# A change to a kernel

A Trainium2 kernel in Tile for eight cores. Each change is traced through the code before it is run; then its result is given, and at the end why.

## The inputs

From the reference program:

~~~python
kernel_name = 'mk_seq_preln_d2_jaxref_r8_4c7b14'
~~~

The reference program's inputs, by name, type and shape, before any split over the cores:

~~~text
L0_attn_z: bfloat16 [4, 1024, 128]
L0_attn_W_qkv: bfloat16 [384, 128]
L0_ffn_w_gate: bfloat16 [352, 128]
L0_ffn_w_up: bfloat16 [352, 128]
L0_ffn_w_down: bfloat16 [128, 352]
L1_attn_w_qkv: bfloat16 [384, 128]
L1_attn_w_out: bfloat16 [128, 128]
L1_attn_b_out: bfloat16 [128]
L1_ffn_router_w: bfloat16 [128, 8]
L1_ffn_w1: bfloat16 [8, 128, 512]
L1_ffn_w2: bfloat16 [8, 512, 128]
L1_ffn_bias: bfloat16 [1, 1, 128]
~~~

## The kernel

This version passes the check below. Parts that the changes do not touch are left out, as marked.

~~~python
import ml_dtypes
import numpy as np
import concourse.bass as bass
import concourse.tile as tile
from concourse import mybir
F32 = mybir.dt.float32
BF = mybir.dt.bfloat16
I32 = mybir.dt.int32
U32 = mybir.dt.uint32
AF = mybir.ActivationFunctionType
OP = mybir.AluOpType
AX = mybir.AxisListType
NPBF = ml_dtypes.bfloat16
SCALE = float(1.0 / np.sqrt(np.float32(8.0)))
EPS = 1e-5
SAFE = 72.0
GROUPS = [list(range(8))]
def input_shard_spec():
    return {"L0_attn_z": (("core_a", "core_b"), None, None)}
def _consts():
    ident = np.eye(128, dtype=np.float32)
    padp = np.zeros((128, 4, 144), np.float32)
# ... lines 23 to 39 left out
    io8 = np.tile(np.arange(8, dtype=np.float32)[None], (128, 1))
    big = np.concatenate([padp.reshape(128, 576), e8, blk], axis=1).astype(NPBF)
    small = np.concatenate([np.ones((128, 1)), gmask, jmask, ones, io8], axis=1).astype(np.float32)
    return ident.astype(NPBF), big, small
def _rot_tables():
    i = np.arange(4, dtype=np.float32)
    theta = (np.float32(10000.0) ** (np.float32(-2.0) * (i - np.float32(1.0)) / np.float32(8))).astype(np.float32)
    m = np.arange(1024, dtype=np.float32)
    ang = (m[:, None] * theta).astype(np.float32)
    c = np.cos(ang).astype(np.float32)
    s = np.sin(ang).astype(np.float32)
    rows = (np.arange(128) % 8) // 2
    cf = c[:, rows].T
    sf = s[:, rows].T
    out = np.zeros((2, 128, 2, 2, 512), np.float32)
    for par in range(2):
        for r in range(2):
            pr = par if r == 0 else 1 - par
            out[par, :, r, 0] = cf[:, pr::2]
            out[par, :, r, 1] = sf[:, pr::2]
    return out.astype(NPBF)
def _masks():
    k = np.arange(128)[:, None]
    q = np.arange(128)[None]
    big = np.float32(3.3e38)
    out = np.zeros((2, 128, 2, 128), np.float32)
    for par in range(2):
        out[par, :, 0] = np.where(k <= q, big, 0)
        out[par, :, 1] = np.where(k < q, big, 0) if par == 0 else np.where(k <= q, big, 0)
    return out.astype(NPBF)
def _rank_mats():
    k = np.arange(128)[:, None]
    q = np.arange(128)[None]
    strict = (k < q).astype(np.float32)
    incl = (k <= q).astype(np.float32)
    one = np.ones((128, 128), np.float32)
    out = np.zeros((8, 128, 3, 8, 128), np.float32)
    for c in range(8):
        for r in range(8):
            if r // 2 < c // 2:
                out[c, :, 0, r] = one
            if r // 2 == c // 2:
                out[c, :, 1, r] = one
                if r == c:
                    out[c, :, 2, r] = strict
                else:
                    out[c, :, 2, r] = strict if c % 2 == 0 else incl
    return out.astype(NPBF)
def kernel(tc: tile.TileContext, ins: dict, outs: list) -> None:
    nc = tc.nc
    PE, DVE, ACT, POOL, SP = nc.tensor, nc.vector, nc.scalar, nc.gpsimd, nc.sync
# ... lines 91 to 99 left out
    with ExitStack() as es:
        cp = es.enter_context(tc.tile_pool(name="cp", bufs=1))
        wk = es.enter_context(tc.tile_pool(name="wk", bufs=2))
        ep = es.enter_context(tc.tile_pool(name="ep", bufs=6))
        pp = es.enter_context(tc.tile_pool(name="pp", bufs=1, space=bass.MemoryType.PSUM))
        def ps_sc(name):
            return pp.tile([128, 2, 512], F32, tag="sc", bufs=3, name=name)
        def ps_av(name):
            return pp.tile([128, 512], F32, tag="av", bufs=1, name=name)
        def ps_ms(name):
            return pp.tile([128, 512], F32, tag="ms", bufs=1, name=name)
        ACT.preload_act_table_set("exp_and_others")
        z = ins["L0_attn_z"]
        x_all = cp.tile([128, 2, 4, 128], BF, name="x_all")
        zv = z[0].rearrange("(n p r) d -> r p n d", p=128, r=2)
        ident = cp.tile([128, 128], BF, name="ident")
        big = cp.tile([128, big_np.shape[1]], BF, name="big")
        small = cp.tile([128, small_np.shape[1]], F32, name="small")
        w0 = cp.tile([128, 3, 128], BF, name="w0")
        for h in range(2):
            for r in range(2):
                SP.dma_start(out=x_all[:, r, 2 * h : 2 * h + 2], in_=zv[r][:, 2 * h : 2 * h + 2])
        ACT.dma_start(out=ident[:], in_=ident_d[:, :])
        ACT.dma_start(out=w0[:], in_=ins["L0_attn_W_qkv"].rearrange("(c p) d -> p c d", p=128))
        SP.dma_start(out=small[:], in_=small_d[:, :])
        ACT.dma_start(out=big[:], in_=big_d[:, :])
        ident = ident[:]
        padp = big[:, 0:576].rearrange("p (g c) -> p g c", g=4)
        e8 = big[:, 576:608]
        blk16 = big[:, 608:624]
        allone = small[:, 0:1]
        gmask = small[:, 1:9]
# ... lines 132 to 136 left out
        partner = (pid_pe + 1 - par_pe * 2).with_bounds(min_val=0, max_val=7)
        pid_sp = SP.partition_id()
        par_sp = pid_sp % 2
        wq_p = cp.tile([128, 4, 128], BF, name="wq_p")
        wk_p = cp.tile([128, 4, 128], BF, name="wk_p")
        mhalf = cp.tile([128, 4], F32, name="mhalf")
        e_t = cp.tile([128, 16], F32, name="e_t")
        vp0 = cp.tile([128, 2, 4, 16, 32], BF, name="vp0")
        negm = cp.tile([128, 4, 512], BF, name="negm")
        def ln_stats(blocks):
            nb = len(blocks)
            st = wk.tile([128, nb, 6], F32, tag=f"st{nb}", name="st")
            mv = wk.tile([128, nb, 2], F32, tag=f"mv{nb}", name="mv")
            rs = wk.tile([128, 2, nb], F32, tag=f"rs{nb}", name="rs")
            for i, b in enumerate(blocks):
                DVE.bn_stats(out=st[:, i, :], in_=b)
            for i in range(nb):
                DVE.bn_aggr(out=mv[:, i, :], in_=st[:, i, :])
            POOL.tensor_scalar(out=rs[:, 0, :], in0=mv[:, :, 1], scalar1=EPS, scalar2=None, op0=OP.add)
            POOL.tensor_tensor(out=rs[:, 1, :], in0=rs[:, 0, :], in1=mhalf[:, 0:nb], op=OP.pow)
            return mv, rs
        def ln_apply(o, x, mv, rs, i):
            DVE.tensor_scalar(
                out=o, in0=x, scalar1=mv[:, i, 0:1], scalar2=rs[:, 1, i : i + 1], op0=OP.subtract, op1=OP.mult
            )
        def fp4(x, o, cols, tag, eng=DVE):
            nbk = cols // 16
            am = wk.tile([128, 2, nbk], F32, tag=tag + "am", name="am")
            s, inv = am[:, 0, :], am[:, 1, :]
            xb = x.rearrange("p (b k) -> p b k", k=16)
            DVE.tensor_reduce(out=s, in_=xb, axis=AX.X, op=OP.max, apply_absolute_value=True)
            DVE.tensor_scalar(out=s, in0=s, scalar1=1.0 / 6.0, scalar2=1e-12, op0=OP.mult, op1=OP.max)
            DVE.reciprocal(out=inv, in_=s)
            DVE.tensor_scalar(out=inv, in0=inv, scalar1=1.0 - 2.0**-22, scalar2=None, op0=OP.mult)
            v = wk.tile([128, cols], F32, tag=tag + "v", name="fv")
            m = wk.tile([128, cols], F32, tag=tag + "m", name="fm")
# ... lines 173 to 186 left out
        z0 = cp.tile([128, 2, 4, 128], BF, name="z0")
        zT = cp.tile([128, 2, 512], BF, name="zT")
        k0 = [cp.tile([128, 2, 512], BF, tag=f"k_{g}", name=f"k0_{g}") for g in range(4)]
        q0 = [cp.tile([128, 2, 512], BF, tag=f"q_{g}", name=f"q0_{g}") for g in range(4)]
        wq_c = cp.tile([128, 128], BF, name="wq_c")
        wk_c = cp.tile([128, 128], BF, name="wk_c")
        wv_c = cp.tile([128, 128], BF, name="wv_c")
        def fill_w0():
# ... lines 195 to 206 left out
            ACT.copy(out=h8(wk_c), in_=wc_v[:, 1])
        def q_proj(gs, lo, hi, shift, alloc=ps_ms):
            qp = alloc("qp")
            w = hi - lo
# ... lines 211 to 231 left out
        def q_late():
            qp = ps_sc("qp")
            for g in range(1, 4):
                o = qp[:, g // 3, (g % 2 == 0) * 256 : (g % 2 == 0) * 256 + 256]
                PE.matmul(o, lhsT=wq_p[:, g, :], rhs=zT[:, bass.ds(par_pe, 1), 256:512], start=True, stop=False)
                PE.matmul(o, lhsT=ident, rhs=negm[:, g, 256:512], start=False, stop=True)
            for g in range(1, 4):
                o = qp[:, g // 3, (g % 2 == 0) * 256 : (g % 2 == 0) * 256 + 256]
                for jp in range(2):
                    DVE.tensor_scalar(
                        out=q0[g][:, jp, 256:512], in0=o, scalar1=jmask[:, jp : jp + 1], scalar2=None, op0=OP.mult
                    )
        def k_proj(g, h, eng):
            lo, hi = h * 256, (h + 1) * 256
            kp = ps_ms("kp")
            for r in range(2):
                PE.matmul(
                    kp[:, r * 256 : (r + 1) * 256], lhsT=wk_p[:, g, :], rhs=zT[:, r, lo:hi], start=True, stop=True
                )
            kv = kp[:].rearrange("p (r c) -> p r c", r=2)
            if eng is ACT:
                ACT.activation(out=k0[g][:, :, lo:hi], in_=kv, func=AF.Identity, bias=onescol)
            else:
                return DVE.tensor_scalar(out=k0[g][:, :, lo:hi], in0=kv, scalar1=onescol, scalar2=None, op0=OP.add)
# ... lines 256 to 272 left out
        bnd = cp.tile([16, 8], F32, name="bnd")
        flagi = cp.tile([1, 1], I32, name="flagi")
        sqs = [None] * 3
        def score_squares(i):
            b = ps_ms("bk")
            if i < 2:
                PE.matmul(b[:], lhsT=wk_c[:], rhs=zT[:, i, :], start=True, stop=True)
            else:
                PE.matmul(b[:], lhsT=wq_c[:], rhs=zT[:, bass.ds(par_pe, 1), :], start=True, stop=True)
            sqs[i] = wk.tile([128, 512], BF, tag="sq", bufs=3, name="sq")
            DVE.tensor_copy(out=sqs[i][:], in_=b[:])
            return POOL.tensor_tensor(out=sqs[i][:], in0=sqs[i][:], in1=sqs[i][:], op=OP.mult)
        def score_norms(i):
            nk = ps_ms("nk")
            PE.matmul(nk[0:16, :], lhsT=blk16, rhs=sqs[i][:], start=True, stop=True)
            DVE.tensor_reduce(out=bnd[:, i : i + 1], in_=nk[0:16, :], axis=AX.X, op=OP.max)
        def score_flag():
            DVE.tensor_tensor(out=bnd[:, 3:4], in0=bnd[:, 0:1], in1=bnd[:, 1:2], op=OP.max)
            DVE.tensor_tensor(out=bnd[:, 4:5], in0=bnd[:, 3:4], in1=bnd[:, 2:3], op=OP.mult)
            DVE.tensor_scalar(
                out=bnd[:, 5:6], in0=bnd[:, 4:5], scalar1=(SAFE / SCALE) ** 2, scalar2=None, op0=OP.is_gt
            )
            bs = ps_ms("bs")
            PE.matmul(bs[0:1, 0:1], lhsT=bnd[:, 5:6], rhs=allone[0:16, :], start=True, stop=True)
            return DVE.tensor_copy(out=flagi[:], in_=bs[0:1, 0:1])
        def find_max():
            for g in range(4):
                q_proj([g], 0, 512, False)
                mx = wk.tile([128, 4, 128], BF, tag="mx_f", bufs=1, name="mx_f")
                DVE.memset(mx[:], 0.0)
                for n in range(4):
                    for j in range(4):
# ... lines 305 to 316 left out
                        )
                    ft = ps_ms("ft")
                    PE.matmul(ft[:, 0:128], lhsT=mx[:, n, :], rhs=ident, start=True, stop=True)
                    DVE.tensor_copy(out=negm[:, g, n * 128 : (n + 1) * 128], in_=ft[:, 0:128])
        pend = []
        def flush():
            while pend:
                pend.pop(0)()
        def pair(av, g, kt, qf, vt, parts, first, last, mask, after=None, into=None):
            cols = sum(p[3] for p in parts)
            es = []
            for jp in range(2):
                ps = ps_sc("s")
                c = 0
                for r, n, qlo, qn in parts:
                    for t in range(2):
                        PE.matmul(
                            ps[:, t, c : c + qn],
                            lhsT=kt[64 * t : 64 * t + 64, r, n * 128 : (n + 1) * 128],
                            rhs=qf(jp)[64 * t : 64 * t + 64, qlo : qlo + qn],
                            start=True,
                            stop=True,
                            tile_position=(64 * t, 0),
                        )
                    c += qn
                e = into[jp] if into else ep.tile([128, 2, 512], BF, tag="e", name="e")
                ACT.activation(out=e[:, :, 0:cols], in_=ps[:, :, 0:cols], func=AF.Exp, scale=SCALE)
                if mask:
                    ev = e[:].rearrange("p t (a c) -> p t a c", a=2)[:, :, :, 0:128]
                    DVE.tensor_tensor(
                        out=ev,
                        in0=ev,
                        in1=msk[:, parts[0][0], :].unsqueeze(1).unsqueeze(1).to_broadcast([128, 2, 2, 128]),
                        op=OP.min,
                    )
                es.append(e)
            flush()
            def weigh():
                c = 0
                for i, (r, n, qlo, qn) in enumerate(parts):
                    alo = qlo % 256
                    for t in range(2):
                        for jp in range(2):
                            j = jp + 2 * t
                            PE.matmul(
                                av[32 * j : 32 * j + 32, alo : alo + qn],
                                lhsT=e8 if vt is None else vt[:, r, n, 4 * j + g, :],
                                rhs=es[jp][:, t, c : c + qn],
                                start=first and i == 0,
                                stop=last and i == len(parts) - 1,
                                tile_position=(0, 32 * j),
                                skip_group_check=True,
                            )
                    c += qn
                if after is not None:
                    after()
            if into is None:
                pend.append(weigh)
            return es
        def finish(av, g, ys, part=None):
            if part is None:
                DVE.tensor_copy(out=ys[:, g, :], in_=av[:, 0:256])
            else:
                DVE.tensor_tensor(out=ys[:, g, :], in0=av[:, 0:256], in1=part, op=OP.add)
        def normalise(ys, out_t):
# ... lines 382 to 392 left out
            rd = wk.tile([128, 2, 16], F32, tag="rd", name="rd")
# ... lines 394 to 399 left out
            )
        def l0_units(s, g, ys, alloc=ps_av):
            avs = []
            def one(n, into=None):
                if n == 0 and not avs:
                    avs.append(alloc("av"))
                av = avs[0]
                return pair(
                    av, g, k0[g], lambda jp: q0[g][:, jp, :], vp0,
                    [(r, n, s * 256, 256) for r in range(2)], n == 0, n == 3, False,
                    (lambda: finish(av, g, ys)) if n == 3 else None, into,
                )
            return [lambda into=None, n=n: one(n, into) for n in range(4)]
        def run(thunks, hooks=None, last=True):
            for i, t in enumerate(thunks):
                t()
                if hooks and i in hooks:
                    hooks[i]()
            if last:
                flush()
        def transpose2(x, tag):
            ps = ps_ms("tp")
            for b in range(2):
                PE.matmul(ps[:, b * 128 : (b + 1) * 128], lhsT=x[:, b, :], rhs=ident, start=True, stop=True)
            o = wk.tile([128, 256], BF, tag=tag, name="tps")
            DVE.tensor_copy(out=o[:], in_=ps[:, 0:256])
            return o
        hq = [cp.tile([128, 384], BF, name=f"hq{b}") for b in range(2)]
        wqz = cp.tile([128, 1152], BF, name="wqz")
        wgu = cp.tile([128, 2, 352], BF, name="wgu")
        wdt = cp.tile([128, 3, 128], BF, name="wdt")
        w1t = cp.tile([128, 3, 128], BF, name="w1t")
        w1x = cp.tile([128, 2, 128], BF, name="w1x")
        wot = cp.tile([128, 128], BF, name="wot")
        def quant_weights():
            POOL.memset(wqz[:, 1120:1152], 0.0)
            for b in range(2):
                POOL.memset(hq[b][:, 352:384], 0.0)
            for lo, hi in ((0, 352), (352, 704), (704, 1056), (1056, 1120)):
                fp4(wall[:, lo:hi], wqz[:, lo:hi], hi - lo, "fh" if hi - lo == 352 else "fl", POOL)
        def turn_ffn():
            ps = ps_sc("wt")
            for i in range(2):
                for c in range(3):
                    PE.matmul(
                        ps[:, i, c * 128 : (c + 1) * 128],
                        lhsT=wqz[:, i * 384 + c * 128 : i * 384 + (c + 1) * 128],
                        rhs=ident,
                        start=True,
                        stop=True,
                    )
            DVE.tensor_copy(out=wgu[:], in_=ps[:, :, 0:352])
# ... lines 452 to 471 left out
        x2 = [cp.tile([128, 2, 128], F32, name=f"x2_{s}") for s in range(2)]
        z3T = [cp.tile([128, 256], BF, name=f"z3T_{s}") for s in range(2)]
        z3e = [cp.tile([128, 8, 256], BF, name=f"z3e_{s}") for s in range(2)]
        kk = cp.tile([128, 2, 512], BF, name="kk")
        kr = cp.tile([128, 2, 512], BF, name="kr")
        qm = [[cp.tile([128, 1024], BF, name=f"qm_0{jp}") for jp in range(2)], None]
        qr = [[cp.tile([128, 1024], BF, name=f"qr_0{jp}") for jp in range(2)], None]
        def ffn(s, yn):
            x1 = cp.tile([128, 2, 128], F32, name=f"x1_{s}")
# ... lines 481 to 483 left out
            zf = wk.tile([128, 2, 128], F32, tag="zf", bufs=1, name="zf")
            for b in range(2):
                ln_apply(zf[:, b, :], x1[:, b, :], mv, rs, b)
            xq = wk.tile([128, 2, 128], BF, tag="xq", bufs=1, name="xq")
# ... lines 488 to 490 left out
            hT = wk.tile([128, 2, 3, 128], BF, tag="hT", bufs=1, name="hT")
            gus = []
            for b in range(2):
# ... lines 494 to 502 left out
                ex = wk.tile([128, 352], F32, tag="ex", name="ex")
                ACT.activation(out=ex[:], in_=gu[:, 0, 0:352], func=AF.Tanh, scale=0.5)
                gus.append((gu, ex))
            for b in range(2):
                gu, ex = gus[b]
                h = wk.tile([128, 352], F32, tag="h", name="h")
# ... lines 509 to 541 left out
            z3 = wk.tile([128, 2, 128], BF, tag="z3", bufs=1, name="z3")
# ... lines 543 to 548 left out
            with tc.collective(replica_groups=GROUPS, shared_outs=[z3e[s][:]], sems=1) as cc:
# ... lines 550 to 552 left out
                )
                cc.wait_inc(recv, inc, acquire=[z3e[s][:]])
        qsrc = [[None, None], [None, None]]
        def l1_proj(s, r):
            src = z3T[s][:] if r == 0 else z3e[s][:, bass.ds(partner, 1), :]
            cs = slice(s * 256, (s + 1) * 256)
            lo = 0 if r == 0 else 1
            C = rot[:, r, 0, cs]
            S = rot[:, r, 1, cs]
            a = ps_ms("pa")
            for c in range(lo, 2):
                PE.matmul(a[:, c * 256 : (c + 1) * 256], lhsT=w1t[:, c, :], rhs=src, start=True, stop=True)
            DVE.tensor_copy(out=kk[:, r, cs], in_=a[:, 256:512])
            if r == 0:
                qa = wk.tile([128, 256], BF, tag="qa", name="qa")
                qb = wk.tile([128, 256], BF, tag="qb", name="qb")
                DVE.tensor_copy(out=qa[:], in_=a[:, 0:256])
            b = ps_ms("pb")
            for c in range(lo, 2):
                PE.matmul(b[:, c * 256 : (c + 1) * 256], lhsT=w1x[:, c, :], rhs=src, start=True, stop=True)
            t1 = wk.tile([128, 2, 256], BF, tag="rt1", name="rt1")
            t2 = wk.tile([128, 2, 256], BF, tag="rt2", name="rt2")
            DVE.tensor_tensor(
                out=t2[:, lo:2, :],
                in0=b[:].rearrange("p (c t) -> p c t", c=2)[:, lo:2, :],
                in1=S.unsqueeze(1).to_broadcast([128, 2 - lo, 256]),
                op=OP.mult,
            )
            DVE.tensor_tensor(out=t1[:, 1, :], in0=kk[:, r, cs], in1=C, op=OP.mult)
            DVE.tensor_tensor(out=kr[:, r, cs], in0=t1[:, 1, :], in1=t2[:, 1, :], op=OP.add)
            if r == 0:
                DVE.tensor_tensor(out=t1[:, 0, :], in0=qa[:], in1=C, op=OP.mult)
                DVE.tensor_tensor(out=qb[:], in0=t1[:, 0, :], in1=t2[:, 0, :], op=OP.add)
                qsrc[s] = [qa, qb]
            v = ps_ms("pv")
            if r == 0:
                for n in range(2):
                    PE.matmul(
                        v[:, n * 128 : (n + 1) * 128],
                        lhsT=z3T[s][:, n * 128 : (n + 1) * 128],
                        rhs=w1t[:, 2, :],
                        start=True,
                        stop=True,
                    )
            else:
                for n in range(2):
                    PE.matmul(
                        v[:, n * 128 : (n + 1) * 128],
                        lhsT=z3e[s][:, bass.ds(partner, 1), n * 128 : (n + 1) * 128],
                        rhs=w1t[:, 2, :],
                        start=True,
                        stop=True,
                    )
            DVE.tensor_copy(
                out=vp1[:, r, 2 * s : 2 * s + 2, :, 0:8],
                in_=v[:, 0:256].rearrange("p (n h d) -> p n h d", n=2, d=8),
            )
        def l1_masks(s, g, eng):
            for dst, x in zip((qm[s], qr[s]), qsrc[s]):
                for jp in range(2):
                    i = 4 * jp + g
                    eng.tensor_scalar(
                        out=dst[jp][:, g * 256 : (g + 1) * 256],
                        in0=x[:],
                        scalar1=gmask[:, i : i + 1],
                        scalar2=None,
                        op0=OP.mult,
                    )
        def l1_units(s, g, todo, after):
            avs = []
            def one(i):
                if i == 0:
                    avs.append(ps_av("av"))
                av = avs[0]
                num, r, m = todo[i]
                diag = num and m == s
                parts = [(r, 2 * m, 0, 256), (r, 2 * m + 1, 128 if diag else 0, 128 if diag else 256)]
                qt = qr[s] if num else qm[s]
                pair(
                    av, g, kr if num else kk,
                    lambda jp: qt[jp][:, g * 256 : (g + 1) * 256],
                    vp1 if num else None, parts, i == 0, i == len(todo) - 1, diag,
                    (lambda: after(av, g)) if i == len(todo) - 1 else None,
                )
            return [lambda i=i: one(i) for i in range(len(todo))]
        fin = [cp.tile([128, 2, 128], BF, name=f"fin_{s}") for s in range(2)]
        fall = [cp.tile([128, 8, 2, 128], BF, name=f"fall_{s}") for s in range(2)]
        x3b = [cp.tile([128, 2, 128], F32, name=f"x3b_{s}") for s in range(2)]
        z4T = [None, None]
        oh = cp.tile([128, 4, 2, 8], BF, name="oh")
        pk = cp.tile([128, 4, 2], F32, name="pk")
        def post_attn(s, yn):
            yt = wk.tile([128, 2, 128], BF, tag="yt", bufs=1, name="yt")
            normalise(yn, yt)
            yT = transpose2(yt, "yT")
            ops = ps_ms("wo")
            for b in range(2):
                PE.matmul(
# ... lines 651 to 655 left out
                )
            ps = ops[:, 0:256].rearrange("p (b c) -> p b c", b=2)
            x3 = cp.tile([128, 2, 128], F32, name=f"x3_{s}")
            DVE.tensor_tensor(
                out=x3[:], in0=x2[s][:], in1=bo[:].unsqueeze(1).to_broadcast([128, 2, 128]), op=OP.add
            )
            DVE.tensor_tensor(out=x3[:], in0=ps, in1=x3[:], op=OP.add)
            DVE.tensor_tensor(
                out=x3b[s][:], in0=x3[:], in1=mb[:].unsqueeze(1).to_broadcast([128, 2, 128]), op=OP.add
            )
            mv, rs = ln_stats([x3[:, b, :] for b in range(2)])
            z4 = wk.tile([128, 2, 128], BF, tag="z4", bufs=1, name="z4")
# ... lines 668 to 679 left out
            lg = wk.tile([128, 2, 8], F32, tag="lg", name="lg")
            DVE.tensor_copy(out=lg[:], in_=lp[:, 0:16].rearrange("p (b e) -> p b e", b=2))
            v8 = wk.tile([128, 2, 8], F32, tag="v8", name="v8")
            ix = wk.tile([128, 2, 8], U32, tag="ix", name="ix")
# ... lines 684 to 686 left out
            ixf = wk.tile([128, 2, 8], F32, tag="ixf", name="ixf")
# ... lines 688 to 694 left out
            DVE.tensor_tensor(
                out=d8[:, 2 * s : 2 * s + 2, :],
                in0=v8[:],
                in1=v8[:, :, 0:1].to_broadcast([128, 2, 8]),
                op=OP.subtract,
            )
# ... lines 701 to 706 left out
            sm = wk.tile([128, 2], F32, tag="smx", name="smx")
            DVE.tensor_reduce(out=sm[:], in_=d8[:, 2 * s : 2 * s + 2, :], axis=AX.X, op=OP.add)
            DVE.reciprocal(out=sm[:], in_=sm[:])
            DVE.tensor_tensor(
                out=pk[:, 2 * s : 2 * s + 2, :],
                in0=d8[:, 2 * s : 2 * s + 2, 0:2],
                in1=sm[:].unsqueeze(2).to_broadcast([128, 2, 2]),
                op=OP.mult,
            )
        d8 = cp.tile([128, 4, 8], F32, name="d8")
        hTm = [[None] * 8, [None] * 8]
        def moe_up(s):
            for e in range(8):
                ps = ps_sc("mu")
                for c in range(4):
                    PE.matmul(
                        ps[:, c // 2, (c % 2) * 256 : (c % 2) * 256 + 256],
                        lhsT=w1s[:, e, c * 128 : (c + 1) * 128],
                        rhs=z4T[s][:],
                        start=True,
                        stop=True,
                    )
                hT = cp.tile([128, 4, 256], BF, tag=f"k_{e}" if s == 0 and e < 4 else f"hm_{s}_{e}", name=f"hm_{s}_{e}")
                ACT.activation(
                    out=hT[:], in_=ps[:].rearrange("p a (b t) -> p (a b) t", b=2), func=AF.Gelu_apprx_tanh
                )
                hTm[s][e] = hT
        gate = cp.tile([128, 4, 8], F32, name="gate")
        def gating():
            ohg = cp.tile([128, 8, 64], BF, name="ohg")
            ohf = oh[:].rearrange("p n k e -> p (n k e)")
            with tc.collective(replica_groups=GROUPS, shared_outs=[ohg[:]], sems=1) as cc:
                (recv,) = cc.sems
                inc = cc.remote_dma_broadcast_einops(ohg[:], ohf, remote_sem=recv, repeat="R p f -> S p R f")
                cc.wait_inc(recv, inc, acquire=[ohg[:]])
            rk = ps_ms("rk")
            for i in range(3):
                for r in range(8):
                    PE.matmul(
                        rk[:, i * 64 : (i + 1) * 64],
                        lhsT=rkm[:, i, r, :],
                        rhs=ohg[:, r, :],
                        start=r == 0,
                        stop=r == 7,
                    )
            pre = wk.tile([128, 4, 16], F32, tag="pre", bufs=1, name="pre")
            DVE.tensor_reduce(
                out=pre[:, 0, :], in_=rk[:, 0:64].rearrange("p (n c) -> p c n", n=4), axis=AX.X, op=OP.add
            )
            for n in range(3):
                DVE.tensor_tensor(
                    out=pre[:, n + 1, :], in0=pre[:, n, :], in1=rk[:, 64 + n * 16 : 80 + n * 16], op=OP.add
                )
            pf = pre[:].rearrange("p n c -> p (n c)")
            DVE.tensor_tensor(out=pf, in0=pf, in1=rk[:, 128:192], op=OP.add)
            kp_ = wk.tile([128, 4, 2, 8], F32, tag="kept", bufs=1, name="kept")
            DVE.scalar_tensor_tensor(
                out=kp_[:].rearrange("p n k e -> p (n k e)"),
                in0=pf,
                scalar=512.0,
                in1=ohf,
                op0=OP.is_lt,
                op1=OP.mult,
            )
            DVE.tensor_tensor(
                out=kp_[:], in0=kp_[:], in1=pk[:].unsqueeze(3).to_broadcast([128, 4, 2, 8]), op=OP.mult
            )
            DVE.tensor_tensor(out=gate[:], in0=kp_[:, :, 0, :], in1=kp_[:, :, 1, :], op=OP.add)
        def moe_down(s):
            for half in range(2):
                if half:
                    two = ps_sc("md")
                    ps = [two[:, b, :] for b in range(2)]
                else:
                    ps = [ps_ms("md")[:], ps_av("md")[:]]
                for b in range(2):
                    for i in range(4):
                        for c in range(4):
                            PE.matmul(
                                ps[b][:, i * 128 : (i + 1) * 128],
                                lhsT=hTm[s][half * 4 + i][:, c, b * 128 : (b + 1) * 128],
                                rhs=w2s[:, half * 4 + i, c, :],
                                start=c == 0,
                                stop=c == 3,
                            )
                for i in range(4):
                    for b in range(2):
                        e = half * 4 + i
                        DVE.scalar_tensor_tensor(
                            out=fin[s][:, b, :] if e == 7 else x3b[s][:, b, :],
                            in0=ps[b][:, i * 128 : (i + 1) * 128],
                            scalar=gate[:, 2 * s + b, e : e + 1],
                            in1=x3b[s][:, b, :],
                            op0=OP.mult,
                            op1=OP.add,
                        )
            with tc.collective(replica_groups=GROUPS, shared_outs=[fall[s][:]], sems=1) as cc:
                (recv,) = cc.sems
                inc = cc.remote_dma_broadcast_einops(
                    fall[s][:].rearrange("p r b d -> p r (b d)"),
                    fin[s][:].rearrange("p b d -> p (b d)"),
                    remote_sem=recv,
                    repeat="R p f -> S p R f",
                )
                cc.wait_inc(recv, inc, acquire=[fall[s][:]])
            ov = out.rearrange("b (n p r) d -> b p r n d", p=128, r=2)
            for b in range(4):
                (SP if b % 2 else ACT).dma_start(
                    out=ov[b][:, :, 2 * s : 2 * s + 2, :], in_=fall[s][:, 2 * b : 2 * b + 2, :, :]
                )
        def ys_tile():
            return wk.tile([128, 4, 256], BF, tag="yn", name="yn")
        ysw = ys_tile()
        EN = mybir.EngineType
        def vp0_fill(n):
            POOL.memset(vp0[:, :, n], 0.0)
            return POOL.memset(vp0[:, :, n, :, 8:9], 1.0)
        def blocks(h):
            return [(r, n) for r in range(2) for n in (2 * h, 2 * h + 1)]
        def normed(h, lns):
            zt = ps_sc("zt")
            for i, (r, n) in enumerate(blocks(h)):
                ln_apply(z0[:, r, n, :], x_all[:, r, n, :], *lns[h], i)
                PE.matmul(zt[:, r, (n % 2) * 128 : (n % 2 + 1) * 128], lhsT=z0[:, r, n, :], rhs=ident, start=True, stop=True)
            return zt
        with tc.manual_schedule(engines={EN.PE, EN.DVE, EN.Activation, EN.Pool}):
# ... lines 833 to 835 left out
            vp0_fill(0)
            lns = []
            for h in range(2):
                lns.append(ln_stats([x_all[:, r, n, :] for r, n in blocks(h)]))
            for n in range(1, 4):
                vp0_fill(n)
            POOL.memset(e_t[:], float(np.e))
            a_pool = POOL.memset(negm[:], 0.0)
            fill_w0()
            zt = normed(0, lns)
            ACT.copy(out=zT[:, :, 0:256], in_=zt[:, :, 0:256])
            k_proj(0, 0, ACT)
            zt = normed(1, lns)
            q_proj([0], 0, 256, False, ps_av)
            us = [l0_units(0, g, ysw) for g in range(4)]
            us[0][0]()
            DVE.tensor_copy(out=zT[:, :, 256:512], in_=zt[:, :, 0:256])
# ... lines 853 to 857 left out
            a_dve = k_proj(1, 0, DVE)
            q_proj([1, 2], 0, 256, False)
            us[0][3]()
            k_proj(1, 1, DVE)
            us[1][0]()
        with tc.issue_after(a_dve.ins), tc.issue_after(a_pool.ins):
            x_own = cp.tile([128, 4, 128], BF, name="x_own")
            SP.dma_start(out=x_own[:], in_=zv[bass.ds(par_sp, 1)].rearrange("r p n d -> p (r n) d"))
            wall = cp.tile([128, 1120], BF, name="wall")
            vp1 = cp.tile([128, 2, 4, 16, 32], BF, name="vp1")
            POOL.memset(wall[96:128, 256:384], 0.0)
            POOL.memset(wall[96:128, 640:768], 0.0)
            POOL.memset(vp1[:], 0.0)
            for i, nm_ in enumerate(("L0_ffn_w_gate", "L0_ffn_w_up")):
                w = ins[nm_]
                SP.dma_start(
                    out=wall[:, i * 384 : i * 384 + 256].rearrange("p (c d) -> p c d", c=2),
                    in_=w[0:256, :].rearrange("(c p) d -> p c d", p=128),
                )
                SP.dma_start(out=wall[0:96, i * 384 + 256 : i * 384 + 384], in_=w[256:352, :])
            SP.dma_start(out=wall[:, 768:1120], in_=ins["L0_ffn_w_down"][:, :])
            wl1 = cp.tile([128, 3, 128], BF, name="wl1")
            SP.dma_start(out=wl1[:], in_=ins["L1_attn_w_qkv"].rearrange("(c p) d -> p c d", p=128))
            wo_n = cp.tile([128, 128], BF, name="wo_n")
            SP.dma_start(out=wo_n[:], in_=ins["L1_attn_w_out"][:, :])
            bo = cp.tile([128, 128], BF, name="bo")
            SP.dma_start(out=bo[:], in_=ins["L1_attn_b_out"][:].partition_broadcast(128))
            mb = cp.tile([128, 128], BF, name="mb")
            SP.dma_start(out=mb[:], in_=ins["L1_ffn_bias"].rearrange("a b d -> (a b d)").partition_broadcast(128))
            rot = cp.tile([128, 2, 2, 512], BF, name="rot")
            SP.dma_start(out=rot[:], in_=rot_d[bass.ds(par_sp, 1)].rearrange("o p r t c -> p (o r) t c"))
            msk = cp.tile([128, 2, 128], BF, name="msk")
            SP.dma_start(out=msk[:], in_=msk_d[bass.ds(par_sp, 1)].rearrange("o p r c -> p (o r) c"))
            rw = cp.tile([128, 8], BF, name="rw")
            SP.dma_start(out=rw[:], in_=ins["L1_ffn_router_w"][:, :])
            w1s = cp.tile([128, 8, 512], BF, name="w1s")
            w2s = cp.tile([128, 8, 4, 128], BF, name="w2s")
            SP.dma_start(out=w1s[:], in_=ins["L1_ffn_w1"].rearrange("e h f -> h e f"))
            SP.dma_start(out=w2s[:], in_=ins["L1_ffn_w2"].rearrange("e (c p) h -> p e c h", p=128))
            rkm = cp.tile([128, 3, 8, 128], BF, name="rkm")
# ... lines 898 to 939 left out
        flush()
        f = ffn(0, ysw)
        next(f)
        ysw = ys_tile()
        run(
            [t for g in range(4) for t in l0_units(1, g, ysw)],
            {1: q_late, 5: lambda: next(f, None)},
        )
        l1_proj(0, 0)
# ... lines 949 to 951 left out
        l1_proj(0, 1)
        f = ffn(1, ysw)
        next(f)
        part = cp.tile([128, 4, 256], F32, name="part")
        def save(av, g):
            DVE.tensor_copy(out=part[:, g, :], in_=av[:, 0:256])
        run([t for g in range(4) for t in l1_units(0, g, [(0, 0, 0), (1, 0, 0), (0, 1, 0), (1, 1, 0)], save)], {8: lambda: next(f, None)})
        qm[1] = [cp.tile([128, 1024], BF, tag=f"q_{jp}", name=f"qm_1{jp}") for jp in range(2)]
        qr[1] = [cp.tile([128, 1024], BF, tag=f"q_{2 + jp}", name=f"qr_1{jp}") for jp in range(2)]
        l1_proj(1, 0)
        l1_proj(1, 1)
        ysw = ys_tile()
        run([t for g in range(4) for t in l1_units(0, g, [(0, 0, 1), (0, 1, 1)], lambda av, g: finish(av, g, ysw, part[:, g, :]))])
        for g in range(4):
            l1_masks(1, g, POOL)
        post_attn(0, ysw)
        ysb = ys_tile()
        run([t for g in range(4) for t in l1_units(1, g, [(k, r, m) for r in range(2) for m in range(2) for k in range(2)], lambda av, g: finish(av, g, ysb))])
        post_attn(1, ysb)
        moe_up(0)
        moe_up(1)
        gating()
        moe_down(0)
        moe_down(1)
~~~

## The check

Each version is built for the chip and then run in the instruction-level simulator with its race detector on. The run must end, and the outputs must be finite and agree with the reference within bounds. A version can fail by a data race, a semaphore race, a deadlock, NaN or inf, wrong values, a read of memory that it has not written, or a refusal by the build. The simulator fills memory that was never written with NaN and refuses most reads of bytes that still belong to an earlier tile. Tile gives a tile its slot at its first write; tiles of one tag take their slots in the order in which the code first writes them, while other ready work may be reordered; a deadlock over slots is found when the kernel is built.

## Change 1, to the kernel above

~~~diff
--- before.py
+++ after.py
@@ -61,11 +61,11 @@
 def _masks():
     k = np.arange(128)[:, None]
     q = np.arange(128)[None]
-    big = np.float32(3.3e38)
+    big = np.float32(-3e38)
     out = np.zeros((2, 128, 2, 128), np.float32)
     for par in range(2):
-        out[par, :, 0] = np.where(k <= q, big, 0)
-        out[par, :, 1] = np.where(k < q, big, 0) if par == 0 else np.where(k <= q, big, 0)
+        out[par, :, 0] = np.where(k <= q, 0, big)
+        out[par, :, 1] = np.where(k < q, 0, big) if par == 0 else np.where(k <= q, 0, big)
     return out.astype(NPBF)
 def _rank_mats():
     k = np.arange(128)[:, None]
@@ -110,15 +110,15 @@
             return pp.tile([128, 512], F32, tag="ms", bufs=1, name=name)
         ACT.preload_act_table_set("exp_and_others")
         z = ins["L0_attn_z"]
-        x_all = cp.tile([128, 2, 4, 128], BF, name="x_all")
+        x_all = cp.tile([128, 4, 2, 128], BF, name="x_all")
         zv = z[0].rearrange("(n p r) d -> r p n d", p=128, r=2)
         ident = cp.tile([128, 128], BF, name="ident")
         big = cp.tile([128, big_np.shape[1]], BF, name="big")
         small = cp.tile([128, small_np.shape[1]], F32, name="small")
         w0 = cp.tile([128, 3, 128], BF, name="w0")
+        zw = z[0].rearrange("(n p r) d -> p n r d", p=128, r=2)
         for h in range(2):
-            for r in range(2):
-                SP.dma_start(out=x_all[:, r, 2 * h : 2 * h + 2], in_=zv[r][:, 2 * h : 2 * h + 2])
+            SP.dma_start(out=x_all[:, 2 * h : 2 * h + 2], in_=zw[:, 2 * h : 2 * h + 2])
         ACT.dma_start(out=ident[:], in_=ident_d[:, :])
         ACT.dma_start(out=w0[:], in_=ins["L0_attn_W_qkv"].rearrange("(c p) d -> p c d", p=128))
         SP.dma_start(out=small[:], in_=small_d[:, :])
@@ -141,7 +141,7 @@
         wk_p = cp.tile([128, 4, 128], BF, name="wk_p")
         mhalf = cp.tile([128, 4], F32, name="mhalf")
         e_t = cp.tile([128, 16], F32, name="e_t")
-        vp0 = cp.tile([128, 2, 4, 16, 32], BF, name="vp0")
+        vp0 = cp.tile([128, 2, 4, 16, 32], BF, tag="vp0", name="vp0")
         negm = cp.tile([128, 4, 512], BF, name="negm")
         def ln_stats(blocks):
             nb = len(blocks)
@@ -335,20 +335,23 @@
                             lhsT=kt[64 * t : 64 * t + 64, r, n * 128 : (n + 1) * 128],
                             rhs=qf(jp)[64 * t : 64 * t + 64, qlo : qlo + qn],
                             start=True,
-                            stop=True,
+                            stop=not mask,
                             tile_position=(64 * t, 0),
+                            skip_group_check=bool(mask),
                         )
                     c += qn
+                if mask:
+                    for t in range(2):
+                        PE.matmul(
+                            ps[:, t, :].rearrange("p (a c) -> p a c", a=2)[:, :, 0:128],
+                            lhsT=ident,
+                            rhs=msk[:, parts[0][0], :].unsqueeze(1).to_broadcast([128, 2, 128]),
+                            start=False,
+                            stop=True,
+                            skip_group_check=True,
+                        )
                 e = into[jp] if into else ep.tile([128, 2, 512], BF, tag="e", name="e")
                 ACT.activation(out=e[:, :, 0:cols], in_=ps[:, :, 0:cols], func=AF.Exp, scale=SCALE)
-                if mask:
-                    ev = e[:].rearrange("p t (a c) -> p t a c", a=2)[:, :, :, 0:128]
-                    DVE.tensor_tensor(
-                        out=ev,
-                        in0=ev,
-                        in1=msk[:, parts[0][0], :].unsqueeze(1).unsqueeze(1).to_broadcast([128, 2, 2, 128]),
-                        op=OP.min,
-                    )
                 es.append(e)
             flush()
             def weigh():
@@ -618,14 +621,19 @@
                         scalar2=None,
                         op0=OP.mult,
                     )
-        def l1_units(s, g, todo, after):
+        def l1_units(s, g, todo, after, share=None):
             avs = []
             def one(i):
                 if i == 0:
-                    avs.append(ps_av("av"))
+                    if share is None:
+                        avs.append(ps_av("av")[:])
+                    else:
+                        if not share[0]:
+                            share[0].append(ps_av("av"))
+                        avs.append(share[0][0][:, share[1] * 256 : (share[1] + 1) * 256])
                 av = avs[0]
                 num, r, m = todo[i]
-                diag = num and m == s
+                diag = bool(num and m == s)
                 parts = [(r, 2 * m, 0, 256), (r, 2 * m + 1, 128 if diag else 0, 128 if diag else 256)]
                 qt = qr[s] if num else qm[s]
                 pair(
@@ -636,7 +644,7 @@
                 )
             return [lambda i=i: one(i) for i in range(len(todo))]
         fin = [cp.tile([128, 2, 128], BF, name=f"fin_{s}") for s in range(2)]
-        fall = [cp.tile([128, 8, 2, 128], BF, name=f"fall_{s}") for s in range(2)]
+        fall = [cp.tile([128, 2, 8, 128], BF, name=f"fall_{s}") for s in range(2)]
         x3b = [cp.tile([128, 2, 128], F32, name=f"x3b_{s}") for s in range(2)]
         z4T = [None, None]
         oh = cp.tile([128, 4, 2, 8], BF, name="oh")
@@ -715,30 +723,46 @@
             )
         d8 = cp.tile([128, 4, 8], F32, name="d8")
         hTm = [[None] * 8, [None] * 8]
-        def moe_up(s):
-            for e in range(8):
-                ps = ps_sc("mu")
-                for c in range(4):
-                    PE.matmul(
-                        ps[:, c // 2, (c % 2) * 256 : (c % 2) * 256 + 256],
-                        lhsT=w1s[:, e, c * 128 : (c + 1) * 128],
-                        rhs=z4T[s][:],
-                        start=True,
-                        stop=True,
-                    )
-                hT = cp.tile([128, 4, 256], BF, tag=f"k_{e}" if s == 0 and e < 4 else f"hm_{s}_{e}", name=f"hm_{s}_{e}")
-                ACT.activation(
-                    out=hT[:], in_=ps[:].rearrange("p a (b t) -> p (a b) t", b=2), func=AF.Gelu_apprx_tanh
-                )
-                hTm[s][e] = hT
-        gate = cp.tile([128, 4, 8], F32, name="gate")
-        def gating():
-            ohg = cp.tile([128, 8, 64], BF, name="ohg")
-            ohf = oh[:].rearrange("p n k e -> p (n k e)")
+        def moe_up(s, e):
+            ps = ps_sc("mu")
+            for c in range(4):
+                PE.matmul(
+                    ps[:, c // 2, (c % 2) * 256 : (c % 2) * 256 + 256],
+                    lhsT=w1s[:, e, c * 128 : (c + 1) * 128],
+                    rhs=z4T[s][:],
+                    start=True,
+                    stop=True,
+                )
+            hT = cp.tile([128, 4, 256], BF, tag=f"k_{e}" if s == 0 and e < 4 else f"hm_{s}_{e}", name=f"hm_{s}_{e}")
+            ACT.activation(out=hT[:], in_=ps[:].rearrange("p a (b t) -> p (a b) t", b=2), func=AF.Gelu_apprx_tanh)
+            hTm[s][e] = hT
+        ymoe = []
+        def moe_down(s, c2, ps, eng):
+            for i in range(2):
+                for b in range(2):
+                    for c in range(4):
+                        PE.matmul(
+                            ps[:, (2 * i + b) * 128 : (2 * i + b + 1) * 128],
+                            lhsT=hTm[s][2 * c2 + i][:, c, b * 128 : (b + 1) * 128],
+                            rhs=w2s[:, 2 * c2 + i, c, :],
+                            start=c == 0,
+                            stop=c == 3,
+                        )
+            o = ymoe[s][:, 2 * c2 : 2 * c2 + 2].rearrange("p e b d -> p (e b d)")
+            if eng is ACT:
+                ACT.copy(out=o, in_=ps)
+            else:
+                DVE.tensor_copy(out=o, in_=ps)
+        gate = cp.tile([128, 4, 8], BF, name="gate")
+        diag = []
+        ohg = cp.tile([128, 8, 64], BF, name="ohg")
+        ohf = oh[:].rearrange("p n k e -> p (n k e)")
+        def gather_picks():
             with tc.collective(replica_groups=GROUPS, shared_outs=[ohg[:]], sems=1) as cc:
                 (recv,) = cc.sems
                 inc = cc.remote_dma_broadcast_einops(ohg[:], ohf, remote_sem=recv, repeat="R p f -> S p R f")
                 cc.wait_inc(recv, inc, acquire=[ohg[:]])
+        def gating():
             rk = ps_ms("rk")
             for i in range(3):
                 for r in range(8):
@@ -772,47 +796,41 @@
                 out=kp_[:], in0=kp_[:], in1=pk[:].unsqueeze(3).to_broadcast([128, 4, 2, 8]), op=OP.mult
             )
             DVE.tensor_tensor(out=gate[:], in0=kp_[:, :, 0, :], in1=kp_[:, :, 1, :], op=OP.add)
-        def moe_down(s):
-            for half in range(2):
-                if half:
-                    two = ps_sc("md")
-                    ps = [two[:, b, :] for b in range(2)]
-                else:
-                    ps = [ps_ms("md")[:], ps_av("md")[:]]
+            for n in range(4):
+                DVE.tensor_tensor(
+                    out=diag[n],
+                    in0=ident.unsqueeze(1).to_broadcast([128, 8, 128]),
+                    in1=gate[:, n, :].unsqueeze(2).to_broadcast([128, 8, 128]),
+                    op=OP.mult,
+                )
+        def moe_weigh(s, acc, es):
+            for e in es:
                 for b in range(2):
-                    for i in range(4):
-                        for c in range(4):
-                            PE.matmul(
-                                ps[b][:, i * 128 : (i + 1) * 128],
-                                lhsT=hTm[s][half * 4 + i][:, c, b * 128 : (b + 1) * 128],
-                                rhs=w2s[:, half * 4 + i, c, :],
-                                start=c == 0,
-                                stop=c == 3,
-                            )
-                for i in range(4):
-                    for b in range(2):
-                        e = half * 4 + i
-                        DVE.scalar_tensor_tensor(
-                            out=fin[s][:, b, :] if e == 7 else x3b[s][:, b, :],
-                            in0=ps[b][:, i * 128 : (i + 1) * 128],
-                            scalar=gate[:, 2 * s + b, e : e + 1],
-                            in1=x3b[s][:, b, :],
-                            op0=OP.mult,
-                            op1=OP.add,
-                        )
+                    PE.matmul(
+                        acc[:, (2 * s + b) * 128 : (2 * s + b + 1) * 128],
+                        lhsT=diag[2 * s + b][:, e, :],
+                        rhs=ymoe[s][:, e, b, :],
+                        start=e == 0,
+                        stop=e == 7,
+                        skip_group_check=True,
+                    )
+        def store(s, acc):
+            DVE.tensor_tensor(
+                out=fin[s][:],
+                in0=acc[:, s * 256 : (s + 1) * 256].rearrange("p (b d) -> p b d", b=2),
+                in1=x3b[s][:],
+                op=OP.add,
+            )
             with tc.collective(replica_groups=GROUPS, shared_outs=[fall[s][:]], sems=1) as cc:
                 (recv,) = cc.sems
                 inc = cc.remote_dma_broadcast_einops(
-                    fall[s][:].rearrange("p r b d -> p r (b d)"),
-                    fin[s][:].rearrange("p b d -> p (b d)"),
-                    remote_sem=recv,
-                    repeat="R p f -> S p R f",
+                    fall[s][:], fin[s][:], remote_sem=recv, repeat="R p n f -> S p n R f"
                 )
                 cc.wait_inc(recv, inc, acquire=[fall[s][:]])
-            ov = out.rearrange("b (n p r) d -> b p r n d", p=128, r=2)
-            for b in range(4):
-                (SP if b % 2 else ACT).dma_start(
-                    out=ov[b][:, :, 2 * s : 2 * s + 2, :], in_=fall[s][:, 2 * b : 2 * b + 2, :, :]
+            ov = out.rearrange("b (n p r) d -> n p b (r d)", p=128, r=2)
+            for n in range(2):
+                (SP if n else ACT).dma_start(
+                    out=ov[2 * s + n], in_=fall[s][:, n].rearrange("p (b r) d -> p b (r d)", r=2)
                 )
         def ys_tile():
             return wk.tile([128, 4, 256], BF, tag="yn", name="yn")
@@ -826,7 +844,7 @@
         def normed(h, lns):
             zt = ps_sc("zt")
             for i, (r, n) in enumerate(blocks(h)):
-                ln_apply(z0[:, r, n, :], x_all[:, r, n, :], *lns[h], i)
+                ln_apply(z0[:, r, n, :], x_all[:, n, r, :], *lns[h], i)
                 PE.matmul(zt[:, r, (n % 2) * 128 : (n % 2 + 1) * 128], lhsT=z0[:, r, n, :], rhs=ident, start=True, stop=True)
             return zt
         with tc.manual_schedule(engines={EN.PE, EN.DVE, EN.Activation, EN.Pool}):
@@ -836,7 +854,7 @@
             vp0_fill(0)
             lns = []
             for h in range(2):
-                lns.append(ln_stats([x_all[:, r, n, :] for r, n in blocks(h)]))
+                lns.append(ln_stats([x_all[:, n, r, :] for r, n in blocks(h)]))
             for n in range(1, 4):
                 vp0_fill(n)
             POOL.memset(e_t[:], float(np.e))
@@ -864,7 +882,7 @@
             x_own = cp.tile([128, 4, 128], BF, name="x_own")
             SP.dma_start(out=x_own[:], in_=zv[bass.ds(par_sp, 1)].rearrange("r p n d -> p (r n) d"))
             wall = cp.tile([128, 1120], BF, name="wall")
-            vp1 = cp.tile([128, 2, 4, 16, 32], BF, name="vp1")
+            vp1 = cp.tile([128, 2, 4, 16, 32], BF, tag="vp1", name="vp1")
             POOL.memset(wall[96:128, 256:384], 0.0)
             POOL.memset(wall[96:128, 640:768], 0.0)
             POOL.memset(vp1[:], 0.0)
@@ -961,15 +979,47 @@
         l1_proj(1, 0)
         l1_proj(1, 1)
         ysw = ys_tile()
-        run([t for g in range(4) for t in l1_units(0, g, [(0, 0, 1), (0, 1, 1)], lambda av, g: finish(av, g, ysw, part[:, g, :]))])
+        for gg in range(2):
+            both = []
+            two = [
+                l1_units(0, 2 * gg + i, [(0, 0, 1), (0, 1, 1)], lambda av, g: finish(av, g, ysw, part[:, g, :]), (both, i))
+                for i in range(2)
+            ]
+            run([u[i] for i in range(2) for u in two], last=gg == 1)
         for g in range(4):
             l1_masks(1, g, POOL)
         post_attn(0, ysw)
         ysb = ys_tile()
         run([t for g in range(4) for t in l1_units(1, g, [(k, r, m) for r in range(2) for m in range(2) for k in range(2)], lambda av, g: finish(av, g, ysb))])
         post_attn(1, ysb)
-        moe_up(0)
-        moe_up(1)
+        gather_picks()
+        ym = cp.tile([128, 2, 8, 2, 128], BF, tag="vp0", name="ymoe")
+        ymoe[:] = [ym[:, s] for s in range(2)]
+        for e in range(8):
+            moe_up(0, e)
+            if e in (3, 5, 7):
+                moe_down(0, (e - 3) // 2, ps_av("md")[:], DVE)
+        moe_up(1, 0)
+        moe_up(1, 1)
+        moe_down(0, 3, ps_av("md")[:], DVE)
+        moe_up(1, 2)
+        moe_up(1, 3)
+        dm = cp.tile([128, 4, 8, 128], BF, tag="vp1", name="diag")
+        diag[:] = [dm[:, n] for n in range(4)]
         gating()
-        moe_down(0)
-        moe_down(1)
+        acc = ps_ms("acc")
+        moe_up(1, 4)
+        moe_up(1, 5)
+        moe_down(1, 0, ps_av("md")[:], DVE)
+        moe_up(1, 6)
+        moe_up(1, 7)
+        moe_weigh(0, acc, range(8))
+        store(0, acc)
+        moe_down(1, 1, ps_av("md")[:], DVE)
+        moe_weigh(1, acc, range(4))
+        two = ps_sc("md")
+        moe_down(1, 2, two[:, 0, :], ACT)
+        moe_weigh(1, acc, range(4, 6))
+        moe_down(1, 3, two[:, 1, :], ACT)
+        moe_weigh(1, acc, range(6, 8))
+        store(1, acc)
~~~

### Trace

1. Hunks in order.
 - `_masks` flips from min-caps (3.3e38/0) to additive values (0/-3e38).
 - `x_all` becomes [p, n, r, d] with two loads through `zw`.
 - `vp0` and later `vp1` receive tags.
 - `pair` adds a mask matmul into the score tile `ps` (tag "sc") and drops the DVE min on `e`.
 - `l1_units` gains `share`, which puts two groups in one "av" tile. `diag` becomes a bool.
 - `fall` is reordered to [p, n, core, d].
 - `moe_up` works per expert. `moe_down` now evacuates expert outputs to `ymoe`. `gate` is BF. `gather_picks` is split from `gating`, which also builds `diag`.
 - `moe_weigh` accumulates gated outputs in `acc` (tag "ms"). `store` adds `x3b` and broadcasts.
 - The main line is resequenced, and `ymoe` and `dm` take the tags "vp0" and "vp1".

2. `x_all`. The load writes `x_all[:, 2*h : 2*h+2]` from `zw[:, 2*h : 2*h+2]`, shapes [128, 2, 2, 128] on both sides. The readers printed were both changed to `x_all[:, n, r, :]`: `normed` and the `ln_stats` list. `blocks(0)` gives n in {0, 1} and `blocks(1)` gives n in {2, 3}, which matches the halves h. Index order is right.

3. Mask values. Is -3e38 legal in bf16 and through the matmul? bf16 has the fp32 exponent range, so it is finite. `ident` times it gives one product of -3e38 plus zeros. Adding a modest score stays finite. Exp of SCALE times that is 0. No NaN arises from this.

4. The score tile under the mask. For a diagonal unit with m = s = 0, `parts` is `(r, 0, 0, 256)` and `(r, 1, 128, 128)`. Tile `ps` is [128, 2, 512] F32, so `ps[:, t, :]` is exactly one 2 KiB bank. Running the loop for bank t = 0:
 - part 0: `start=True`, columns 0:256. The bank's written-bits clear, then 0:256 are set.
 - part 1: c = 256, `start=True`, columns 256:384. Does this touch the bits of 0:256? The Trainium skill's PSUM page states that a first matmul clears the bits of the whole bank in every quadrant it writes, whichever columns it writes. All four quadrants are written. So 0:256 become clear and 256:384 are set; the data stays.
 - mask: `start=False`, output `[:, 0:128]` of each 256-column half, that is columns 0:128 and 256:384. Columns 256:384 have set bits and add. Columns 0:128 have clear bits and are overwritten.
 So the scores of key block 2m against queries 0:128 are replaced by the mask itself. After Exp, the allowed entries are exp(0) = 1 instead of exp(SCALE * score). Bank t = 1 goes the same way, as do r = 0 and r = 1, both jp, all g, and s = 1. `skip_group_check=bool(mask)` removes a check and leaves the bits alone. The result is finite and wrong.

5. Shared "av" tile. `both` gives halves 0:256 and 256:512 of one bank. The order in `[u[i] for i in range(2) for u in two]` is A0, B0, A1, B1, with A = group 2gg and B = 2gg+1. Each `weigh` starts when `first and i == 0`:
 - A0: part 0 starts on columns 0:256 in quadrants j = 0..3, and part 1 adds.
 - B0: starts on columns 256:512 in the same four quadrants, so A's bits clear.
 - A1: `first` is False, so its first part finds clear bits on 0:256 and overwrites A0's sum. Its second part adds.
 - B1: its bits are still set, so it adds properly.
 Group A therefore loses the contribution of `(0, 0, 1)`, the keys of r = 0, m = 1. These are denominator units (num = 0, `vt` is None, so the lhsT is `e8`), so the denominators of groups 0 and 2 lack 256 of 1024 keys for the s = 0 queries. That is a large relative error, and it does not depend on how big the scores are.

6. Does the deferred flush disturb this? `run(..., last=gg == 1)` leaves B1's `weigh` and its `finish` pending. The next trip's first `pair` calls `flush()` before its own `weigh` is queued, so the old tile is read before the new "av" tile is first written. With bufs=1 that order holds, and no slot cycle appears here.

7. `moe_weigh`. For s = 0, e = 0: b = 0 starts on columns 0:128, then b = 1 starts on 128:256 in the same bank and quadrants, clearing b = 0's bits. At e = 1, b = 0 has `start=False` and overwrites, so expert 0's gated output is lost for b = 0. For e = 2..7 it adds. With s = 1 the same happens at columns 256:384. Its starts also clear the s = 0 bits, but those groups have finished by then and their data remains readable. So expert 0 is dropped for tokens in blocks b = 0 wherever its gate is nonzero.

8. MoE order. `moe_down(0, c2)` runs at e = 3, 5, 7 with c2 = 0, 1, 2, using experts up to 2*c2+1 = 1, 3, 5, all produced. c2 = 3 follows after e = 7. For s = 1, c2 = 0 runs after e = 5 and the others after e = 7. Each `ymoe` range is written before its weigh: range(4) after c2 = 0, 1; (4, 6) after c2 = 2; (6, 8) after c2 = 3. `acc` holds the one "ms" slot and nothing later printed asks for it. These orders close.

9. Tag reuse. `vp0` is 2*4*16*32 = 4096 bf16, 8192 bytes; `ym` is 2*8*2*128 = 4096. `dm` is 4*8*128 = 4096, equal to `vp1`. The last printed reads of `vp0` and `vp1` are the `weigh` matmuls flushed before `post_attn(1, ysb)`; `ym` and `dm` are first written later. `vp0` may also be read in left-out lines; they precede in code order. Slots match in size and order.

10. Output path. `fin[s]` [p, n, f] goes to `fall` [p, n, R, f]. `ov[2*s+n]` is [p, b, (r d)] and the source is `(b r) d` with R = 2b + r, so core pairs land on their rows. `gate` in bf16 rounds by well under a percent.

11. Weighing. Operands, tags and orders close. Three places let a `start=True` clear a bank's bits under an open sum: step 4 (scores overwritten), step 5 (a quarter of the denominator keys lost in two groups) and step 7 (expert 0 lost). All are fixed by PE program order, hence on every schedule, and raise no error. Step 4 is met first. Values remain finite, so the forecast is a mismatch with the reference.

Verdict before the run: it gives wrong values (chance of passing: 10 in 100).

### Result

The version passed the check.

## Why change 1 passed

A near version was refused by the build:

~~~text
ValueError: Not enough space for pool "ep" with 12 kb per partition, max_allocated=0 in MemoryType.SB. There was 6.625 kb per partition left
Pool allocated at kernel.py:103
~~~

From that version to this one:

~~~diff
--- before.py
+++ after.py
@@ -755,5 +755,5 @@
                 DVE.tensor_copy(out=o, in_=ps)
         gate = cp.tile([128, 4, 8], BF, name="gate")
-        diag = [cp.tile([128, 8, 128], BF, name=f"diag_{n}") for n in range(4)]
+        diag = []
         ohg = cp.tile([128, 8, 64], BF, name="ohg")
         ohf = oh[:].rearrange("p n k e -> p (n k e)")
@@ -799,5 +799,5 @@
             for n in range(4):
                 DVE.tensor_tensor(
-                    out=diag[n][:],
+                    out=diag[n],
                     in0=ident.unsqueeze(1).to_broadcast([128, 8, 128]),
                     in1=gate[:, n, :].unsqueeze(2).to_broadcast([128, 8, 128]),
@@ -883,5 +883,5 @@
             SP.dma_start(out=x_own[:], in_=zv[bass.ds(par_sp, 1)].rearrange("r p n d -> p (r n) d"))
             wall = cp.tile([128, 1120], BF, name="wall")
-            vp1 = cp.tile([128, 2, 4, 16, 32], BF, name="vp1")
+            vp1 = cp.tile([128, 2, 4, 16, 32], BF, tag="vp1", name="vp1")
             POOL.memset(wall[96:128, 256:384], 0.0)
             POOL.memset(wall[96:128, 640:768], 0.0)
@@ -1005,4 +1005,6 @@
         moe_up(1, 2)
         moe_up(1, 3)
+        dm = cp.tile([128, 4, 8, 128], BF, tag="vp1", name="diag")
+        diag[:] = [dm[:, n] for n in range(4)]
         gating()
         acc = ps_ms("acc")
~~~

The deciding rule is SBUF space, and it comes from the near version's message. There `diag` was four separate tiles of 8 × 128 bf16, 2 KiB each, so 8 KiB per partition. Pool "ep" needs 6 × 2 KiB = 12 KiB and 6.625 KiB was left, a shortfall of 5.375 KiB. Here `dm = cp.tile([128, 4, 8, 128], BF, tag="vp1", name="diag")` takes the slot of `vp1`, which is the same 8192 bytes. If nothing else differs, 14.625 KiB is left and "ep" fits.

The sharing is sound because `vp1` is last read in print by the numerator units of `l1_units(1, ...)`, flushed by `run` before `post_attn(1, ysb)`. `dm` is first written inside `gating()`, after `diag[:] = [dm[:, n] for n in range(4)]`.

The three overlapping `start=True` places did not fail the check. The Trainium skill's PSUM page says such a start clears the written-bits of the whole bank in the quadrants written, so on that rule partial sums would be lost. The pass does not bear this out. The simulator may clear fewer bits than the page says, or the losses may lie within the bounds; neither was run. The pass says nothing about the chip.

The trace in hindsight. Steps 4, 5 and 7 carried the forecast. Their loop orders and column numbers recount correctly, and the PSUM page supports the clearing rule for the chip. Their unchecked assumption was that the simulator applies that rule to `start=True` and that the loss would exceed the check's bounds. `skip_group_check=bool(mask)` shows only that a check was waived; no printed line shows how the simulator clears. The passing version still has all three patterns. In the printed lines of the earlier kernel each accumulation finished before another start in its bank and quadrants, for example the `start=c == 0`, `stop=c == 3` runs in `moe_down`, so those lines never tested the point.

Step 11's "raise no error" is the page's statement, but "mismatch with the reference" did not follow for this checker. Step 9 matched the slot sizes, 4096 elements each, and the order rightly, but did not name the space that the sharing saves, which is where the near version was refused.

To carry over. When new tiles are added to a nearly full SBUF, count the bytes that a shared tag saves, and check that the old tile's last read precedes the new tile's first write. When `start=True` groups interleave in one PSUM bank and quadrant, keep the forecast for the checker apart from the skill's statement about the chip.
